# A change to a kernel

A Trainium2 kernel in raw Bass. Each change is traced through the code before it is run; then its result is given, and at the end why.

## The inputs

From the reference program:

~~~python
kernel_name = 'mk_flamingo_gated_d4_seqx_r8_d970b9'
~~~

The reference program's inputs, by name, type and shape:

~~~text
x: float32 [4, 256, 256]
ctx_512: float32 [4, 256, 64]
g_xattn: float32 [4]
g_ffn: float32 [4]
L0_xattn_Wq: float32 [64, 64]
L0_xattn_Wk: float32 [64, 64]
L0_xattn_gamma_raw: float32 []
L0_ffn_gate_w: float32 [16, 256]
L0_ffn_w13: float32 [16, 352, 256]
L0_ffn_w2: float32 [16, 256, 176]
L0_ffn_sw13: float32 [704, 256]
L0_ffn_sw2: float32 [256, 352]
L1_xattn_Wq: float32 [2048, 256]
L1_xattn_w_kc_q: float32 [16, 128, 192]
L1_xattn_w_kc_kv: float32 [16, 128, 64]
L1_xattn_W_qr: float32 [16, 192, 64]
L1_xattn_W_kr: float32 [16, 64, 64]
L1_xattn_Wo: float32 [256, 2048]
L1_ffn_w1: float32 [704, 256]
L1_ffn_w2: float32 [704, 256]
L1_ffn_w3: float32 [256, 704]
L2_xattn_Wc: float32 [256, 256]
L2_xattn_bc: float32 [256]
L2_ffn_W_base: float32 [256, 256]
L2_ffn_b_base: float32 [256]
L2_ffn_W_router: float32 [8, 256]
L2_ffn_A_w: float32 [8, 8, 256]
L2_ffn_B_w: float32 [8, 256, 8]
L3_xattn_Wq: float32 [256, 256]
L3_xattn_Wkv_expand: float32 [512, 64]
L3_xattn_Wout: float32 [256, 256]
L3_ffn_Wr: float32 [256, 8]
L3_ffn_br: float32 [8]
L3_ffn_Wd: float32 [8, 256, 16]
L3_ffn_bd: float32 [8, 16]
L3_ffn_Wu: float32 [8, 16, 256]
L3_ffn_bu: float32 [8, 256]
~~~

## The kernel

This version passes the check below. Parts that the changes do not touch are left out, as marked.

~~~python
from contextlib import ExitStack
import concourse.bass as bass
from concourse import mybir
F32 = mybir.dt.float32
BF16 = mybir.dt.bfloat16
ACT = mybir.ActivationFunctionType
ALU = mybir.AluOpType
AX = mybir.AxisListType.X
P = 128
NB = 4
S = 256
D = 256
TILES = NB * S // P
NH = 16
DC = 64
TOPK = int(S * 0.3)
E0, I0, K0 = 16, 176, 6
# ... lines 18 to 23 stand in the diff
E2, R2 = 8, 8
E3, R3 = 8, 16
LOW = -3.0e38
BONUS = 3.0 * (1.0 - 1.0 / 625.0)
# ... lines 28 to 37 stand in the diff
}
def front(phase, b):
    if phase == "latent":
# ... lines 41 to 46 left out
def attention_fills(phase):
# ... lines 48 to 50 left out
    order = sum(front(phase, 0), [])
# ... lines 52 to 61 left out
    for b in range(NB):
# ... lines 63 to 83 left out
        if ahead:
            order.append((7, "max", b + 1, 0))
            if not stacked:
                order.append((7, "turn", b + 1, 0))
        if stacked:
# ... lines 89 to 97 stand in the diff
                banks[bank].append((phase, what, b, k))
        else:
            for bank, n in FILLS[phase].items():
                banks[bank] += [(phase, b, k) for b in range(NB) for k in range(n)]
    return banks
BANK_FILLS = all_fills()
def fills_before(phase, bank):
    for n, key in enumerate(BANK_FILLS[bank]):
        if key[0] in PHASES[PHASES.index(phase):]:
            return n
    return len(BANK_FILLS[bank])
def fill(phase, bank, b, k):
    return fills_before(phase, bank) + b * FILLS[phase][bank] + k + 1
def fill_at(phase, what, b, k=0):
    for bank, keys in BANK_FILLS.items():
        if (phase, what, b, k) in keys:
            return bank, keys.index((phase, what, b, k)) + 1
    raise KeyError((phase, what, b, k))
def build(nc, a, out):
    with ExitStack() as ctx:
        def sb(name, shape, dt=F32):
            return ctx.enter_context(nc.sbuf_tensor(name, shape, dt))
        def sem(name):
            return ctx.enter_context(nc.semaphore(name))
        PS = ctx.enter_context(nc.psum_tensor("PS", [P, 8, 512], F32))
        X = sb("X", [P, TILES, D])
# ... lines 124 to 131 left out
        ident = sb("ident", [P, P])
        identb = sb("identb", [P, P], BF16)
        ones = sb("ones", [P, P])
# ... lines 135 to 138 left out
        W_g = sb("W_g", [P, 2, F0])
        W_u = sb("W_u", [P, 2, F0])
        W_d = sb("W_d", [P, CH0, D])
        W_r = sb("W_r", [P, 2, E0])
        sel_e = sb("sel_e", [3 * PART, F0], BF16)
# ... lines 144 to 147 left out
        CT = [sb(f"CT{p}", [3 * PART, S], BF16) for p in range(2)]
# ... lines 149 to 158 left out
        NW = sb("NW", [P, 2, NH * DC])
        PM = sb("PM", [P, NH // 2, D])
# ... lines 161 to 164 left out
        def areas(flat, start):
            at = [start]
            def cut(parts, *shape):
                n = 1
                for x in shape:
                    n *= x
                v = flat[0:parts, at[0]:at[0] + n]
                at[0] += n
                assert at[0] <= flat.shape[1]
                if len(shape) == 2:
                    return v.rearrange("p (a b) -> p a b", a=shape[0])
                if len(shape) == 3:
                    return v.rearrange("p (a b c) -> p a b c", a=shape[0], b=shape[1])
                return v
            return cut
        arena = sb("arena", [P, 8992])
        FG = NH // 4
        fold_w = []
# ... lines 183 to 186 left out
        W_d_flat = W_d[:, :, :].rearrange("p a b -> p (a b)")
        cut = areas(arena, 0)
# ... lines 189 to 194 left out
        cut = areas(arena, 0)
        VB = [cut(P, 2, 512) for _ in range(2)]
        cut = areas(arena, 4096 + 2048)
        OTN, OTR = cut(P, 4, S), cut(P, 4, S)
# ... lines 199 to 213 stand in the diff
                n *= x
            v = cut(parts, n // 2).bitcast(BF16)
# ... lines 216 to 218 left out
        cut = areas(W_d_flat, 0)
# ... lines 220 to 222 left out
        cut = areas(mlp_w, 0)
        KS = [half(cut, ALL_ROWS, NH, S) for _ in range(2)]
        NM3, RM = sb("NM3", [NH, 3, S], BF16), sb("RM", [NH, S])
        cut = areas(W_g[:, :, :].rearrange("p a b -> p (a b)"), 0)
# ... lines 227 to 233 left out
        cut = areas(W_u[:, :, :].rearrange("p a b -> p (a b)"), 0)
# ... lines 235 to 243 left out
        sel_den = sb("sel_den", [P, P])
        maskS = sb("maskS", [P, P], BF16)
# ... lines 246 to 252 stand in the diff
        HW = sb("HW", [P, 2, P])
        HWT = sb("HWT", [P, S])
# ... lines 255 to 259 left out
        filled = [sem(f"bank_filled{k}") for k in range(8)]
        drained = [sem(f"bank_drained{k}") for k in range(8)]
        consts_set = sem("consts_set")
        ident_ready = sem("ident_ready")
# ... lines 264 to 270 stand in the diff
        stored = sem("stored")
        v_step = sem("v_step")
# ... lines 273 to 291 stand in the diff
        exp_ready = sem("exp_ready")
        block = ctx.enter_context(nc.Block())
        def pairs(eng, body):
            with eng.Fori(0, NB // 2) as j:
                for p in range(2):
                    body(j * 2 + p, p, (j * 2 + 1) if p == 0 else (j * -2 + 2))
# ... lines 298 to 301 left out
        def _(sp):
            xv = a["x"].rearrange("(t p) d -> p t d", p=P)
            sp.dma_start(ctxT[0:DC, :], a["ctxT"]).then_inc(first_loaded, 16)
            sp.dma_start(wqk0[:, :, :], a["wqk0"]).then_inc(first_loaded, 16)
            sp.dma_start(ident[:, :], a["ident"]).then_inc(first_loaded, 16)
            sp.dma_start(gates[:, :], a["gates"]).then_inc(first_loaded, 16)
            sp.dma_start(X[:, :, :], xv).then_inc(first_loaded, 16)
            def fold_group(n):
# ... lines 310 to 338 stand in the diff
                              (wb_2, "wb_2"), (ra_2, "ra_2"), (bt_2, "bt_2"),
                              (biasb_2, "biasb_2"), (wq_3, "wq_3"), (wk_3, "wk_3"), (wv_3, "wv_3"),
# ... lines 341 to 343 left out
                sp.dma_start(dst, a[name]).then_inc(late_loaded, 16)
            def place_max(phase):
                for b in range(NB):
                    if phase == "latent":
                        bank, value = fill_at(phase, "max", b)
                        sp.wait_ge(drained[bank], value)
                        sp.dma_start(qT1[b % 2][DC:DC + 1, :, :], NMT).then_inc(max_placed, 16)
                        continue
                    sp.wait_ge(max_split, b + 1 + (NB if phase == "causal" else 0))
                    for part in range(3):
                        row = ROWS + part
                        sp.dma_start(QS[b % 2][row:row + 1, :, :], NM3[:, part, :]).then_inc(max_placed, 16)
            place_max("latent")
            sp.wait_ge(filled[6], fill("ternary", 6, NB - 1, 0))
            for p in range(2):
                sp.dma_start(KS[p][ROWS:ALL_ROWS, :, :], a["key_ones"]).then_inc(ones_set, 16)
# ... lines 360 to 362 left out
            for b in range(NB):
                sp.wait_ge(drained[6], fill("adapter", 6, b, 0))
                sp.dma_start(ov[:, 2 * b:2 * b + 2, :], X[:, 2 * b:2 * b + 2, :]).then_inc(stored, 16)
            sp.wait_ge(stored, 16 * NB)
        LATE = 16 * 18
        @block.gpsimd
        def _(pool):
            def rstd(n, first=False):
                pool.wait_ge(mv_ready, n + 1)
                if not first:
                    pool.wait_ge(xn_ready, n)
                pool.tensor_tensor(RS[:, :], MV[:, :, 1], eps[:, :], ALU.add).then_inc(g_step, 1)
# ... lines 375 to 390 stand in the diff
            def rotate(b):
                p = b % 2
                if b >= 2:
                    bank, value = fill_at("latent", "y", b - 2)
# ... lines 395 to 401 left out
                pool.tensor_tensor(v2, ctxNs[:, 2 * b:2 * b + 2, :], rn[1], ALU.mult).then_inc(kv_ready, 1)
                pool.wait_ge(kv_ready, n + 1)
                pool.tensor_tensor(r3[:, :], ctxT[0:DC, s], ropeT[:, 0, :], ALU.mult)
                pool.tensor_tensor(r4[:, :], ctxTs[:, s], ropeT[:, 1, :], ALU.mult).then_inc(kv_ready, 1)
                pool.wait_ge(kv_ready, n + 2)
                pool.tensor_tensor(VV[p][:, :, DC:2 * DC], v1, v2, ALU.add).then_inc(kv_ready, 1)
                pool.wait_ge(kv_ready, n + 3)
                pool.tensor_tensor(KR[p][0:DC, :], r3[:, :], r4[:, :], ALU.add).then_inc(kv_ready, 1)
# ... lines 410 to 418 left out
            pool.wait_ge(thr_ready, 1)
            for k, (w, c) in enumerate(((w12[:, 0:2, :], 0), (w12[:, 2:4, :], 1), (w3[:, 0:5, :], 2),
# ... lines 421 to 424 left out
                pool.tensor_scalar(less[0:parts, 0:n], wf, thr[0:parts, 1, c:c + 1], None, ALU.is_lt) \
                    .then_inc(ternary_ready, 1)
                pool.tensor_scalar(wf, wf, thr[0:parts, 0, c:c + 1], None, ALU.is_gt) \
                    .then_inc(ternary_ready, 1)
                pool.wait_ge(ternary_ready, 3 * k + 2)
                pool.tensor_tensor(wf, wf, less[0:parts, 0:n], ALU.subtract).then_inc(ternary_ready, 1)
                pool.wait_ge(ternary_ready, 3 * k + 3)
# ... lines 432 to 440 left out
        def _(act):
            act.wait_ge(first_loaded, 16 * N_FIRST)
            act.activation(TG[:, 0:8], gates[:, 0:8], ACT.Tanh)
            act.activation(TG[:, 8:9], gates[:, 8:9], ACT.Tanh, scale=0.5).then_inc(gates_ready, 1)
            act.activation(identb[:, :], ident[:, :], ACT.Copy).then_inc(ident_ready, 1)
            for k in range(2):
                act.wait_ge(qk_filled, k + 1)
                act.activation(qk0[:, k, :], PS[0:DC, 4 + 2 * k:6 + 2 * k, :].rearrange("p a b -> p (a b)"),
# ... lines 449 to 479 stand in the diff
                                          bias=NMAX[:, i:i + 1], accum_out=Z[:, i:i + 1])
                last.then_inc(drained[7], 1)
                for c in range(PAIRS0):
                    g = c % 2
                    act.wait_ge(filled[g], fill("moe", g, b, c // 2))
                    if c >= 2:
                        act.wait_ge(drained[g], fill("moe", g, b, c // 2 - 1))
                    else:
                        act.wait_ge(drained[g], fill("moe", g, b, -1))
                    if c == PAIRS0 - 1:
                        act.activation(tanh_g[0:F0 % P, g, 0:S], PS[0:F0 % P, g, 0:S], ACT.Tanh, scale=0.5) \
                            .then_inc(tanh_ready, 1)
                    else:
# ... lines 493 to 509 stand in the diff
                             (qT1[b % 2][0:DC, 2 * i + 1, :], PS[DC:P, i % 2, 0:S]))
            def turned_and_max(phase, b, turn_first):
                if turn_first:
                    xt_out(fill_at(phase, "turn", b)[1], (b + 1) % 2)
# ... lines 514 to 527 left out
            for b in range(NB):
                if b < NB - 1:
                    latent_queries(b + 1)
                for hp in range(NH // 2):
# ... lines 532 to 534 left out
                    if hp >= 2:
                        act.wait_ge(filled[6], fill_at("latent", "o", b, hp - 2)[1])
# ... lines 537 to 542 left out
            def ternary(b, p, nb):
                for k in range(CH1):
                    m = min(P, H1 - k * P)
                    act.wait_ge(filled[k % 3], fill("ternary", k % 3, b, k // 3))
                    if k >= 2:
                        act.wait_ge(drained[(k - 2) % 3], fill("ternary", (k - 2) % 3, b, (k - 2) // 3))
                    else:
                        act.wait_ge(drained[(k + 1) % 3], fill("ternary", (k + 1) % 3, b, -1))
# ... lines 551 to 617 left out
        def _(dve):
            done = [0, 0]
            parts = [0]
            def part():
                k = parts[0] % 4
                parts[0] += 1
                dve.memset(carrier[:, k:k + 1], 0.0)
            def start(at_):
                done[0], done[1] = at_, 0
            def link(ins):
                ins.then_inc(v_step, 1)
                done[1] += 1
                dve.wait_ge(v_step, done[0] + done[1])
            def loop(name, body, count):
                base = v_total[0]
                def one(b, p, nb):
                    start(base + b * count)
                    body(b, p, nb)
                    assert done[1] == count, (name, done[1])
                pairs(dve, one)
                v_total[0] = base + NB * count
                start(v_total[0])
            v_total = [0]
            def stats(b):
                link(dve.bn_stats(BN[:, 0, :], X[:, b * 2, :]))
                link(dve.bn_stats(BN[:, 1, :], X[:, b * 2 + 1, :]))
                part()
                dve.bn_aggr(MV[:, 0, :], BN[:, 0, :])
                dve.bn_aggr(MV[:, 1, :], BN[:, 1, :]).then_inc(mv_ready, 1)
            def normalise(n, b, used):
                dve.wait_ge(rstd_ready, n + 1)
                if used is not None:
                    dve.wait_ge(filled[7], used)
                for i in range(2):
                    last = dve.tensor_scalar(XN[:, i, :], X[:, b * 2 + i, :], MV[:, i, 0:1], RS[:, i:i + 1],
                                             ALU.subtract, ALU.mult)
                last.then_inc(xn_ready, 1)
            def prepare_stats(phase, b, nb):
                stats(nb)
            def prepare_norm(phase, b, nb):
                normalise(pre_no(phase, b) + NB, nb, fill(phase, 7, b, -1))
            def add_residual(phase, b, k, gate):
                dve.wait_ge(filled[6], fill(phase, 6, b, k))
                xb = X[:, bass.ds(b * 2, 2), :]
                dve.scalar_tensor_tensor(xb, PS[:, 6, :].rearrange("p (a d) -> p a d", a=2), gate, xb,
                                         ALU.mult, ALU.add).then_inc(drained[6], 1)
                dve.wait_ge(drained[6], fill(phase, 6, b, k))
# ... lines 665 to 673 left out
            link(dve.tensor_scalar(CA[:, 2:3], TG[:, 8:9], -0.5, 0.5, ALU.mult, ALU.add))
            link(dve.tensor_tensor(CA[:, 0:1], CA[:, 2:3], TG[:, 0:1], ALU.mult))
            link(dve.tensor_scalar(CA[:, 3:4], TG[:, 8:9], 0.125, 0.125, ALU.mult, ALU.add))
            link(dve.tensor_tensor(CA[:, 1:2], CA[:, 3:4], TG[:, 0:1], ALU.mult))
# ... lines 678 to 744 stand in the diff
                link(dve.tensor_tensor(CM[:, :, 0:E0], SC[:, :, 0:E0], REP[:, :, 0:E0], ALU.subtract))
                link(dve.tensor_reduce(SU[:, :], CM[:, :, 0:E0], AX, ALU.add))
                link(dve.tensor_scalar(SU[:, :], SU[:, :], 1e-20, None, ALU.add))
# ... lines 748 to 757 left out
                for c in range(PAIRS0):
# ... lines 759 to 762 left out
                    dve.scalar_tensor_tensor(gated[0:m, 0:n], tanh_g[0:m, g, 0:n], 1.0, PS[0:m, g, 0:n],
                                             ALU.add, ALU.mult).then_inc(drained[g], 1)
                    dve.wait_ge(drained[g], fill("moe", g, b, c // 2))
                    dve.wait_ge(filled[2 + g], fill("moe", 2 + g, b, c // 2))
                    dve.tensor_tensor(hidden[0:m, 0:n], gated[0:m, 0:n], PS[0:m, 2 + g, 0:n], ALU.mult) \
                        .then_inc(drained[2 + g], 1)
                    dve.wait_ge(drained[2 + g], fill("moe", 2 + g, b, c // 2))
                    dve.wait_ge(filled[4 + g], fill("moe", 4 + g, b, c // 2))
                    if c >= 2:
# ... lines 772 to 790 stand in the diff
                v_total[0] = done[0] + done[1]
                start(v_total[0])
            def prepare_next(phase, b, counted=False):
                nb = (b + 1) % NB
# ... lines 795 to 799 left out
            def output(phase, b, gate):
                bank, value = fill_at(phase, "y", b)
                dve.wait_ge(filled[bank], value)
                xb = X[:, 2 * b:2 * b + 2, :]
                dve.scalar_tensor_tensor(xb, PS[:, bank, :].rearrange("p (a d) -> p a d", a=2), gate, xb,
                                         ALU.mult, ALU.add).then_inc(drained[bank], 1)
                dve.wait_ge(drained[bank], value)
            def maximum(phase, b, h):
                bank, value = fill_at(phase, "s", b, h)
                if h == 0:
                    dve.wait_ge(filled[7], fill_at(phase, "max", b - 1)[1] if b else fills_before(phase, 7))
# ... lines 811 to 818 left out
            def divide(b, hp):
# ... lines 820 to 822 left out
                dve.tensor_tensor(OT1[:, hp, :], OT1[:, hp, :], RD[:, hp % 2, :], ALU.mult).then_inc(divided, 1)
# ... lines 824 to 839 left out
            def ternary(b, p, nb):
                dve.wait_ge(filled[6], fill("ternary", 6, b, -1))
                for k in range(CH1):
                    m = min(P, H1 - k * P)
                    dve.wait_ge(tanh1_ready, b * CH1 + k + 1)
# ... lines 845 to 954 left out
            for b in range(NB):
                start(v_total[0])
                dve.wait_ge(filled[0], fill("adapter", 0, b, 0))
# ... lines 958 to 960 left out
                dve.tensor_reduce(NMAX[:, :], LG[:, :, 0:E3], AX, ALU.max, negate=True).then_inc(nmax_ready, 1)
# ... lines 962 to 990 left out
        def _(pe):
            mm = pe.matmul
# ... lines 993 to 1003 left out
            for b in range(NB):
                for i in range(2):
# ... lines 1006 to 1049 stand in the diff
                    pe.wait_ge(drained[7], drain)
                for c in range(2):
                    for i in range(2):
                        last = pe.transpose(PS[:, 7, c * S + i * P:c * S + (i + 1) * P],
                                            XN[:, i, c * P:(c + 1) * P], ident[:, :])
                last.then_inc(filled[7], 1)
            def prepare(phase, b):
                k = FILLS[phase][7] - 1
# ... lines 1058 to 1070 stand in the diff
                                  start=c == 0, stop=c == 1)
                last.then_inc(filled[7], 1)
                def chunks(c):
# ... lines 1074 to 1091 left out
                def down(c):
                    k = 4 + c % 2
                    pe.wait_ge(drained[k], fill("moe", k, b, c // 2))
                    if c == 0:
                        pe.wait_ge(down_loaded, 16 * 2)
                        free("moe", 6, b, 0)
                    for f, e, f0, m in chunks(c):
                        for i in range(2):
                            last = mm(PS[:, 6, i * D:(i + 1) * D], H[0:m, c % 2, e, i * P:(i + 1) * P],
                                      W_d[0:m, f, :], start=f == 0 and i == 0, stop=f == CH0 - 1,
# ... lines 1102 to 1132 stand in the diff
                    pe.wait_ge(drained[bank], value)
                bank = begin(phase, "max", b)
                for i in range(2):
                    last = pe.transpose(PS[0:NH, bank, i * P:(i + 1) * P], NM[:, i, :], ident[:, :])
                last.then_inc(filled[bank], 1)
            def turned_next(phase, b):
                bank, value = fill_at(phase, "turn", b)
                turn(pre_no(phase, b) + NB, value - 1, None)
            def xt_there(phase, b):
                if b == 0:
# ... lines 1143 to 1149 stand in the diff
                    bank = begin("latent", "q", b, i)
                    for c in range(2):
                        last = mm(PS[:, bank, 0:S], NW[:, c, i * P:(i + 1) * P], XT[b % 2][:, c, :],
# ... lines 1153 to 1238 left out
            def attention(phase):
# ... lines 1240 to 1262 left out
                def stacked(b, n, kind):
                    done = 2 * b + (2 * NB if causal else 0)
# ... lines 1265 to 1433 left out
def kernel(**inputs):
# ... lines 1435 to 1463 left out
    arrays["wq1"] = groups(g["L1_xattn_Wq"].reshape(NH, P, D)).transpose(0, 2, 1, 3)
    arrays["wkq1T"] = groups(g["L1_xattn_w_kc_q"]).reshape(4, 4, P, 2, 96).transpose(0, 4, 3, 1, 2)
    arrays["wqr1T"] = groups(g["L1_xattn_W_qr"]).transpose(0, 3, 1, 2)
    arrays["wkr1T"] = groups(g["L1_xattn_W_kr"]).transpose(0, 3, 1, 2)
    arrays["wkv1"] = groups(g["L1_xattn_w_kc_kv"]).transpose(0, 2, 1, 3)
    arrays["wo1T"] = groups(g["L1_xattn_Wo"].T.reshape(NH, P, D)).transpose(0, 2, 1, 3)
# ... lines 1470 to 1476 left out
    w12 = np.concatenate([chunked(g["L1_ffn_w1"].T), chunked(g["L1_ffn_w2"].T)], axis=1)
    arrays["w12"], arrays["w3T"] = w12, g["L1_ffn_w3"].T
    def slots(rows, cols=0):
# ... lines 1480 to 1495 left out
        for block, part in enumerate(pairings[keys]):
# ... lines 1497 to 1531 left out
~~~

## The check

Each version is built for the chip and then run in the instruction-level simulator with its race detector on. The run must end, and the outputs must be finite and agree with the reference within bounds. A version can fail by a data race, a semaphore race, a deadlock, NaN or inf, wrong values, a read of memory that it has not written, or a refusal by the build. The simulator fills memory that was never written with NaN and refuses most reads of bytes that still belong to an earlier tile.

## Change 1, to the kernel above

~~~diff
--- before.py
+++ after.py
@@ -18,6 +18,7 @@
 F0 = E0 * I0 + 2 * I0
 CH0 = -(-F0 // P)
 PAIRS0 = -(-CH0 // 2)
+SLICE0 = 4 * 2 * P
 PART = E0 + 1
 H1 = 704
 CH1 = -(-H1 // P)
@@ -28,10 +29,14 @@
 KEY_HEADS = {"grouped": 4, "causal": NH}
 ROWS = 6 * 16
 ALL_ROWS = ROWS + 3
+FOLD_AT = 3
+ROUNDS_AT = {1: (0, 1), 2: (2, 3), 3: (4, 5), 4: (6,), 5: (7,), 6: (8,), 7: (9,)}
+GRAPH_AT = 9
+TURN_AT = 11
 PHASES = ["moe", "latent", "ternary", "grouped", "lora", "causal", "adapter"]
 ATTENTIONS = ("latent", "grouped", "causal")
 FILLS = {
-    "moe": {0: 7, 1: 6, 2: 7, 3: 6, 4: 7, 5: 6, 6: 1, 7: 3},
+    "moe": {0: 7, 1: 6, 2: 7, 3: 6, 4: 7, 5: 6, 6: 1},
     "ternary": {0: 2, 1: 2, 2: 2, 6: 1, 7: 1},
     "lora": {0: 1, 1: 1, 6: 1, 7: 1},
     "adapter": {0: 1, 1: 1, 6: 1, 7: 1},
@@ -89,9 +94,19 @@
             order += [(7, "den", b, 2)] + projected + [(7, "den", b, 3)]
         order.append((6 if stacked else 7, "y", b, 0))
     return order
+def moe_fills():
+    order = [("fold", 0, k) for k in range(4)] + [("graph", 0, 0), ("turn", -1, 0)]
+    for b in range(NB):
+        order += [("router", b, 0), ("combine", b, 0)]
+        if b + 1 < NB:
+            order += [("fold", b + 1, k) for k in range(4)] + [("graph", b + 1, 0)]
+        else:
+            order.append(("abs", 0, 0))
+        order.append(("turn", b, 0))
+    return [("moe",) + key for key in order]
 def all_fills():
     banks = {k: ["start"] for k in range(8)}
-    banks[7].append("first")
+    banks[7] += moe_fills()
     for phase in PHASES:
         if phase in ATTENTIONS:
             for bank, what, b, k in attention_fills(phase):
@@ -199,15 +214,12 @@
         fold_b = sb("fold_b", [96, 4, 2, DC])
         fold_c = sb("fold_c", [P, 4, DC])
         wqk0 = sb("wqk0", [DC, 2, DC])
-        cut = areas(W_d[:, :, :].rearrange("p a b -> p (a b)"), 0)
-        sim = [cut(P, 2, S) for _ in range(2)]
-        sg = [cut(P, 2, S) for _ in range(2)]
-        work = cut(P, 2, S)
-        AM = [cut(P, 2, S) for _ in range(2)]
-        qk0 = cut(DC, 2, NB * S)
-        S2 = cut(P, 2, S)
+        qk0 = areas(W_d_flat, 0)(DC, 2, NB * S)
+        mlp_w = sb("mlp_w", [P, 4 * H1 + CH1 * D])
+        cut = areas(mlp_w, 0)
+        sim = [cut(P, 2, S) for _ in range(NB)]
+        sg, work, AM, S2 = cut(P, 2, S), cut(P, 2, S), cut(P, 2, S), cut(P, 2, S)
         g8 = sb("g8", [P, 2, 8])
-        mlp_w = sb("mlp_w", [P, 4 * H1 + CH1 * D])
         def half(cut, parts, *shape):
             n = 1
             for x in shape:
@@ -246,7 +258,7 @@
         maskT = sb("maskT", [P, P], BF16)
         cut = areas(mlp_w, 0)
         w12, w3 = cut(P, 4, H1), cut(P, CH1, D)
-        absum = sb("absum", [P, 4])
+        absum, mean_w = sb("absum", [P, 4]), sb("mean_w", [P, 4])
         thr = sb("thr", [P, 2, 3])
         less = mlp_tmp[:, 0:2 * H1]
         HD = areas(arena, 0)(P, CH1, S)
@@ -264,7 +276,8 @@
         first_loaded = sem("first_loaded")
         fold_loaded = [sem(f"fold_loaded{n}") for n in range(2)]
         down_loaded = sem("down_loaded")
-        expert_loaded = sem("expert_loaded")
+        router_loaded = sem("router_loaded")
+        expert_loaded = [sem(f"expert_loaded{k}") for k in range(3)]
         rope_loaded = sem("rope_loaded")
         mlp_loaded = sem("mlp_loaded")
         late_loaded = sem("late_loaded")
@@ -273,19 +286,16 @@
         g_step = sem("g_step")
         gates_ready = sem("gates_ready")
         qk_filled, qk_copied = sem("qk_filled"), sem("qk_copied")
-        sim_filled, sim_scaled = sem("sim_filled"), sem("sim_scaled")
+        sim_filled, sim_scaled, sg_ready = sem("sim_filled"), sem("sim_scaled"), sem("sg_ready")
         masked = sem("masked")
-        turned = sem("turned")
         graph_added = sem("graph_added")
-        fold_filled, fold_copied = sem("fold_filled"), sem("fold_copied")
         mv_ready, rstd_ready, xn_ready = sem("mv_ready"), sem("rstd_ready"), sem("xn_ready")
         nmax_ready, comb_ready = sem("nmax_ready"), sem("comb_ready")
         tanh_ready, h_used = sem("tanh_ready"), sem("h_used")
         kv_ready = sem("kv_ready")
         max_placed, max_split = sem("max_placed"), sem("max_split")
         parts_ready, ones_set = sem("parts_ready"), sem("ones_set")
-        abs_ready, abs_summed, thr_ready, ternary_ready = \
-            sem("abs_ready"), sem("abs_summed"), sem("thr_ready"), sem("ternary_ready")
+        abs_ready, thr_ready, ternary_ready = sem("abs_ready"), sem("thr_ready"), sem("ternary_ready")
         tanh1_ready = sem("tanh1_ready")
         probs_used = sem("probs_used")
         norm_ready, divided = sem("norm_ready"), sem("divided")
@@ -310,29 +320,34 @@
                 for dst, name in zip(fold_w[n % 2], ("wq1", "wkq1T", "wqr1T", "wkr1T", "wkv1", "wo1T")):
                     sp.dma_start(dst, a[name][n]).then_inc(fold_loaded[n % 2], 16)
             fold_group(0)
+            sp.dma_start(W_r[:, :, :], a["w_r0"]).then_inc(router_loaded, 16)
+            sp.dma_start(sel_e[:, :], a["sel_e"]).then_inc(router_loaded, 16)
+            for k in range(3):
+                cols = slice(k * SLICE0, min((k + 1) * SLICE0, F0))
+                sp.dma_start(W_g[:, :, cols], a["w_g0"][:, :, cols]).then_inc(expert_loaded[k], 16)
+                sp.dma_start(W_u[:, :, cols], a["w_u0"][:, :, cols]).then_inc(expert_loaded[k], 16)
+                if k == 0:
+                    sp.wait_ge(sim_filled, 1)
+                    full = F0 // P
+                    sp.dma_start(W_d[:, 0:full, :], a["w_d0"][0:full * P, :].rearrange("(c p) d -> p c d", p=P)) \
+                        .then_inc(down_loaded, 16)
+                    sp.dma_start(W_d[0:F0 - full * P, full, :], a["w_d0"][full * P:F0, :]) \
+                        .then_inc(down_loaded, 16)
             fold_group(1)
-            sp.dma_start(W_r[:, :, :], a["w_r0"]).then_inc(expert_loaded, 16)
-            sp.dma_start(sel_e[:, :], a["sel_e"]).then_inc(expert_loaded, 16)
-            sp.dma_start(W_g[:, :, :], a["w_g0"]).then_inc(expert_loaded, 16)
-            sp.dma_start(W_u[:, :, :], a["w_u0"]).then_inc(expert_loaded, 16)
-            for n in range(2, FG):
-                sp.wait_ge(fold_filled, 4 * (n - 2) + 4)
-                fold_group(n)
             sp.dma_start(ctxN[:, :, :], a["ctx"].rearrange("(t p) d -> p t d", p=P)).then_inc(rope_loaded, 16)
             sp.dma_start(ctxNs[:, :, :], a["ctx_swapped"].rearrange("(t p) d -> p t d", p=P)) \
                 .then_inc(rope_loaded, 16)
             sp.dma_start(ropeN[:, :, :, :], a["ropeN"]).then_inc(rope_loaded, 16)
             sp.dma_start(ropeT[:, :, :], a["ropeT"]).then_inc(rope_loaded, 16)
+            for n in range(2, FG):
+                sp.wait_ge(filled[7], fill_at("moe", "fold", n - 2, 3)[1])
+                fold_group(n)
+            sp.wait_ge(graph_added, NB)
             sp.dma_start(w12[:, :, :], a["w12"]).then_inc(mlp_loaded, 16)
             full = H1 // P
             sp.dma_start(w3[:, 0:full, :], a["w3T"][0:full * P, :].rearrange("(c p) d -> p c d", p=P)) \
                 .then_inc(mlp_loaded, 16)
             sp.dma_start(w3[0:H1 - full * P, full, :], a["w3T"][full * P:H1, :]).then_inc(mlp_loaded, 16)
-            sp.wait_ge(graph_added, NB)
-            full = F0 // P
-            sp.dma_start(W_d[:, 0:full, :], a["w_d0"][0:full * P, :].rearrange("(c p) d -> p c d", p=P)) \
-                .then_inc(down_loaded, 16)
-            sp.dma_start(W_d[0:F0 - full * P, full, :], a["w_d0"][full * P:F0, :]).then_inc(down_loaded, 16)
             sp.wait_ge(filled[6], fill("moe", 6, NB - 1, 0))
             sp.dma_start(ctxTs, a["ctxT_swapped"]).then_inc(rope_loaded, 16)
             for dst, name in ((stack, "stack"), (wv_2, "sel_v2"), (wo_2, "wo_2"),
@@ -375,16 +390,14 @@
                 pool.wait_ge(g_step, n + 1)
                 pool.tensor_tensor(RS[:, :], RS[:, :], neg_half[:, :], ALU.pow).then_inc(rstd_ready, 1)
             pool.wait_ge(consts_set, 1)
-            def graph(b, p, nb):
-                rstd(b, first=True)
-            pairs(pool, graph)
-            rstd(NB)
+            rstd(0, first=True)
+            for n in range(1, 2 * NB + 1):
+                rstd(n)
             BASE = NB
             def prepare(phase):
                 def body(b, p, nb):
                     rstd(pre_no(phase, b) + BASE)
                 return body
-            pairs(pool, prepare("moe"))
             pool.wait_ge(rope_loaded, 16 * 5)
             pool.wait_ge(first_loaded, 16 * N_FIRST)
             pool.wait_ge(consts_set, 1)
@@ -449,31 +462,35 @@
                                ACT.Copy).then_inc(qk_copied, 1)
             act.wait_ge(sim_filled, 1)
             for b in range(NB):
-                p = b % 2
-                if b >= 2:
-                    act.wait_ge(graph_added, b - 1)
-                src = PS[:, b, :].rearrange("p (a b) -> p a b", a=2)
-                act.activation(sim[p], src, ACT.Copy, scale=0.0625)
-                act.activation(sg[p], src, ACT.Tanh, scale=0.03125).then_inc(sim_scaled, 1)
-                n = 4 * b
-                act.wait_ge(fold_filled, n + 1)
-                act.activation(fold_b[:, :, :, :], PS[0:96, 6, :].rearrange("p (h c d) -> p h c d", h=4, c=2),
-                               ACT.Copy).then_inc(fold_copied, 1)
-                act.wait_ge(fold_filled, n + 2)
-                act.activation(fold_c[:, :, :], PS[:, 7, 0:4 * DC].rearrange("p (h d) -> p h d", h=4),
-                               ACT.Copy).then_inc(fold_copied, 1)
-                act.wait_ge(fold_filled, n + 3)
-                act.activation(NW[:, :, n * DC:(n + 4) * DC], PS[:, 6, :].rearrange("p (c n) -> p c n", c=2),
-                               ACT.Copy).then_inc(fold_copied, 1)
-                act.wait_ge(fold_filled, n + 4)
-                act.activation(PM[:, 2 * b:2 * b + 2, :], PS[:, 7, :].rearrange("p (h d) -> p h d", h=2),
-                               ACT.Copy).then_inc(fold_copied, 1)
+                act.activation(sim[b], PS[:, b, :].rearrange("p (a b) -> p a b", a=2), ACT.Copy, scale=0.0625) \
+                    .then_inc(sim_scaled, 1)
+            def edge_gates(b):
+                act.wait_ge(sim_scaled, b + 1)
+                if b:
+                    act.wait_ge(masked, b)
+                act.activation(sg, sim[b], ACT.Tanh, scale=0.5).then_inc(sg_ready, 1)
+            def evacuate(phase, what, b, k, *copies):
+                bank, value = fill_at(phase, what, b, k)
+                act.wait_ge(filled[bank], value)
+                for dst, src in copies:
+                    last = act.activation(dst, src, ACT.Copy)
+                last.then_inc(drained[bank], 1)
+            def fold_out(n, k):
+                dst, src = [(fold_b[:, :, :, :], PS[0:96, 7, :].rearrange("p (h c d) -> p h c d", h=4, c=2)),
+                            (fold_c[:, :, :], PS[:, 7, 0:4 * DC].rearrange("p (h d) -> p h d", h=4)),
+                            (NW[:, :, 4 * n * DC:(4 * n + 4) * DC], PS[:, 7, :].rearrange("p (c n) -> p c n", c=2)),
+                            (PM[:, 2 * n:2 * n + 2, :], PS[:, 7, :].rearrange("p (h d) -> p h d", h=2))][k]
+                evacuate("moe", "fold", n, k, (dst, src))
+            edge_gates(0)
+            for k in range(4):
+                fold_out(0, k)
             def xt_out(value, p):
                 act.wait_ge(filled[7], value)
                 act.activation(XT[p][:, :, :], PS[:, 7, :].rearrange("p (c s) -> p c s", c=2), ACT.Copy) \
                     .then_inc(drained[7], 1)
-            xt_out(fills_before("moe", 7), 0)
-            def moe(b, p, nb):
+            xt_out(fill_at("moe", "turn", -1)[1], 0)
+            for b in range(NB):
+                p = b % 2
                 act.wait_ge(nmax_ready, b + 1)
                 for i in range(2):
                     last = act.activation(EX[:, i, :], PS[:, 7, i * E0:(i + 1) * E0], ACT.Exp,
@@ -493,17 +510,14 @@
                         act.activation(tanh_g[:, g, :], PS[:, g, :], ACT.Tanh, scale=0.5) \
                             .then_inc(tanh_ready, 1)
                     if c == 1:
-                        act.wait_ge(filled[7], fill("moe", 7, b, 1))
-                        act.activation(CT[p][:, :], PS[0:3 * PART, 7, 0:P].bitcast(BF16), ACT.Copy) \
-                            .then_inc(drained[7], 1)
-                xt_out(fill("moe", 7, b, 2), 1 - p)
-            pairs(act, moe)
-            def evacuate(phase, what, b, k, *copies):
-                bank, value = fill_at(phase, what, b, k)
-                act.wait_ge(filled[bank], value)
-                for dst, src in copies:
-                    last = act.activation(dst, src, ACT.Copy)
-                last.then_inc(drained[bank], 1)
+                        evacuate("moe", "combine", b, 0, (CT[p][:, :], PS[0:3 * PART, 7, 0:P].bitcast(BF16)))
+                    if b + 1 < NB:
+                        if c == 2:
+                            edge_gates(b + 1)
+                        if FOLD_AT <= c < FOLD_AT + 4:
+                            fold_out(b + 1, c - FOLD_AT)
+                    if c == TURN_AT:
+                        xt_out(fill_at("moe", "turn", b)[1], 1 - p)
             def latent_queries(b):
                 for i in range(NH // 2):
                     evacuate("latent", "q", b, i, (qT1[b % 2][0:DC, 2 * i, :], PS[0:DC, i % 2, 0:S]),
@@ -678,67 +692,81 @@
             link(dve.tensor_scalar(CA[:, 2:3], TG[:, 5:6], 0.5, None, ALU.mult))
             v_total[0] = 5
             rounds = (TOPK - 1) // 8
-            def graph(b, p, nb):
-                stats(b)
-                dve.wait_ge(sim_scaled, b + 1)
-                n = 0
-                for r in range(rounds + 1):
-                    cur = sim[p] if r == 0 else work
-                    part()
+            def graph_round(b, r):
+                if r == 0:
+                    dve.wait_ge(sim_scaled, b + 1)
+                cur = sim[b] if r == 0 else work
+                for i in range(2):
+                    last = dve.max(g8[:, i, :], cur[:, i, :])
+                link(last)
+                if r < rounds:
                     for i in range(2):
-                        last = dve.max(g8[:, i, :], cur[:, i, :])
+                        last = dve.match_replace(work[:, i, :], g8[:, i, :], cur[:, i, :], LOW)
                     link(last)
-                    if r < rounds:
-                        part()
-                        for i in range(2):
-                            last = dve.match_replace(work[:, i, :], g8[:, i, :], cur[:, i, :], LOW)
-                        link(last)
-                link(dve.tensor_scalar(sg[p], sg[p], 1.0, None, ALU.add))
+            def graph_mask(b):
+                dve.wait_ge(sg_ready, b + 1)
+                link(dve.tensor_scalar(sg, sg, 1.0, None, ALU.add))
                 kth = (TOPK - 1) % 8
                 for i in range(2):
-                    last = dve.scalar_tensor_tensor(AM[p][:, i, :], sim[p][:, i, :], g8[:, i, kth:kth + 1],
-                                                    sg[p][:, i, :], ALU.is_ge, ALU.mult)
+                    last = dve.scalar_tensor_tensor(AM[:, i, :], sim[b][:, i, :], g8[:, i, kth:kth + 1],
+                                                    sg[:, i, :], ALU.is_ge, ALU.mult)
                 last.then_inc(masked, 1)
-                normalise(b, b, None)
-                dve.wait_ge(xn_ready, b + 1)
-                xb = X[:, bass.ds(b * 2, 2), :]
+                dve.wait_ge(masked, b + 1)
+            def graph_norm(b):
+                normalise(2 * b, b, fill_at("moe", "turn", b - 2)[1] if b else None)
+                dve.wait_ge(xn_ready, 2 * b + 1)
+                xb = X[:, 2 * b:2 * b + 2, :]
                 link(dve.scalar_tensor_tensor(xb, XN[:, :, :], CA[:, 0:1], xb, ALU.mult, ALU.add))
-                dve.wait_ge(masked, b + 1)
-                dve.wait_ge(turned, b + 1)
-                link(dve.tensor_tensor(S2, AM[p], PS[:, 4 + p, :].rearrange("p (a s) -> p a s", a=2),
-                                       ALU.add))
+            def graph_add(b):
+                bank, value = fill_at("moe", "graph", b)
+                dve.wait_ge(filled[bank], value)
+                dve.tensor_tensor(S2, AM, PS[:, bank, :].rearrange("p (a s) -> p a s", a=2), ALU.add) \
+                    .then_inc(drained[bank], 1)
+                dve.wait_ge(drained[bank], value)
+                xb = X[:, 2 * b:2 * b + 2, :]
                 dve.scalar_tensor_tensor(xb, S2, CA[:, 1:2], xb, ALU.mult, ALU.add).then_inc(graph_added, 1)
                 dve.wait_ge(graph_added, b + 1)
-            loop("graph", graph, 2 + 2 * rounds + 1 + 1 + 2)
+            start(v_total[0])
             stats(0)
-            normalise(NB, 0, None)
-            dve.wait_ge(mlp_loaded, 16 * 3)
-            link(dve.memset(absum[:, :], 0.0))
-            dve.tensor_reduce(absum[:, 0:1], w12[:, 0:2, :].rearrange("p a b -> p (a b)"), AX, ALU.add,
-                              apply_absolute_value=True)
-            dve.tensor_reduce(absum[:, 1:2], w12[:, 2:4, :].rearrange("p a b -> p (a b)"), AX, ALU.add,
-                              apply_absolute_value=True)
-            dve.tensor_reduce(absum[:, 2:3], w3[:, 0:5, :].rearrange("p a b -> p (a b)"), AX, ALU.add,
-                              apply_absolute_value=True)
-            dve.tensor_reduce(absum[0:H1 - 5 * P, 3:4], w3[0:H1 - 5 * P, 5, :], AX, ALU.add,
-                              apply_absolute_value=True).then_inc(abs_ready, 1)
-            v_total[0] = done[0] + done[1]
+            for r in range(rounds + 1):
+                graph_round(0, r)
+            graph_mask(0)
+            graph_norm(0)
+            graph_add(0)
+            stats(0)
+            normalise(1, 0, None)
             dve.wait_ge(consts_set, 1)
-            def moe(b, p, nb):
-                dve.wait_ge(filled[7], fill("moe", 7, b, 0))
+            def weight_sums():
+                dve.wait_ge(mlp_loaded, 16 * 3)
+                link(dve.memset(absum[:, :], 0.0))
+                for k, w in enumerate((w12[:, 0:2, :], w12[:, 2:4, :], w3[:, 0:5, :])):
+                    dve.tensor_reduce(absum[:, k:k + 1], w.rearrange("p a b -> p (a b)"), AX, ALU.add,
+                                      apply_absolute_value=True)
+                dve.tensor_reduce(absum[0:H1 - 5 * P, 3:4], w3[0:H1 - 5 * P, 5, :], AX, ALU.add,
+                                  apply_absolute_value=True).then_inc(abs_ready, 1)
+            def thresholds():
+                bank, value = fill_at("moe", "abs", 0)
+                dve.wait_ge(filled[bank], value)
+                dve.tensor_copy(mean_w[:, :], PS[:, bank, 0:4]).then_inc(drained[bank], 1)
+                dve.wait_ge(drained[bank], value)
+                link(dve.tensor_tensor(mean_w[:, 2:3], mean_w[:, 2:3], mean_w[:, 3:4], ALU.add))
+                link(dve.tensor_scalar(mean_w[:, 0:3], mean_w[:, 0:3], 1.0 / (H1 * D), 1e-8, ALU.mult, ALU.add))
+                dve.tensor_scalar(thr[:, 0, :], mean_w[:, 0:3], 0.5, None, ALU.mult)
+                dve.tensor_scalar(thr[:, 1, :], mean_w[:, 0:3], -0.5, None, ALU.mult).then_inc(thr_ready, 1)
+            for b in range(NB):
+                bank, value = fill_at("moe", "router", b)
+                dve.wait_ge(filled[bank], value)
                 dve.tensor_reduce(NMAX[:, :], PS[:, 7, 0:2 * E0].rearrange("p (a e) -> p a e", a=2), AX, ALU.max,
                                   negate=True).then_inc(nmax_ready, 1)
-                dve.wait_ge(drained[7], fill("moe", 7, b, 0))
+                dve.wait_ge(drained[bank], value)
                 link(dve.reciprocal(RZ[:, :], Z[:, :]))
                 for i in range(2):
                     last = dve.tensor_scalar(SC[:, i, 0:E0], EX[:, i, :], RZ[:, i:i + 1], None, ALU.mult)
                 link(last)
-                part()
                 for i in range(2):
                     last = dve.max(T8[:, i, :], SC[:, i, 0:E0])
                 link(last)
                 link(dve.memset(T8[:, :, K0:8], LOW))
-                part()
                 for i in range(2):
                     last = dve.match_replace(REP[:, i, :], T8[:, i, :], SC[:, i, :], 0.0)
                 link(last)
@@ -772,19 +800,29 @@
                         dve.wait_ge(h_used, b * (PAIRS0 - 1) + c - 1)
                     dve.tensor_tensor(H[0:m, g, :, :].rearrange("p a s -> p (a s)")[:, 0:n], hidden[0:m, 0:n],
                                       PS[0:m, 4 + g, 0:n], ALU.mult).then_inc(drained[4 + g], 1)
-                    if c == 8:
-                        prepare_stats("moe", b, nb)
-                    if c == 10:
-                        prepare_norm("moe", b, nb)
+                    if b + 1 < NB:
+                        if c == 0:
+                            stats(b + 1)
+                        for r in ROUNDS_AT.get(c, ()):
+                            graph_round(b + 1, r)
+                        if c == 4:
+                            graph_norm(b + 1)
+                        if c == 7:
+                            graph_mask(b + 1)
+                        if c == GRAPH_AT - 1:
+                            graph_add(b + 1)
+                    else:
+                        if c == 2:
+                            weight_sums()
+                        if c == GRAPH_AT - 1:
+                            thresholds()
+                    if c == GRAPH_AT - 1:
+                        stats((b + 1) % NB)
+                    if c == GRAPH_AT:
+                        normalise(2 * b + 3 if b + 1 < NB else 2 * NB, (b + 1) % NB,
+                                  fill_at("moe", "turn", b - 1)[1])
                 add_residual("moe", b, 0, TG[:, 4:5])
-            loop("moe", moe, 15)
-            dve.wait_ge(abs_summed, 1)
-            link(dve.tensor_copy(less[:, 0:4], PS[:, 7, 0:4]))
-            link(dve.tensor_tensor(less[:, 2:3], less[:, 2:3], less[:, 3:4], ALU.add))
-            link(dve.tensor_scalar(less[:, 0:3], less[:, 0:3], 1.0 / (H1 * D), 1e-8, ALU.mult, ALU.add))
-            link(dve.tensor_scalar(thr[:, 0, :], less[:, 0:3], 0.5, None, ALU.mult))
-            dve.tensor_scalar(thr[:, 1, :], less[:, 0:3], -0.5, None, ALU.mult).then_inc(thr_ready, 1)
-            v_total[0] += 4
+            v_total[0] = done[0] + done[1]
             def sequence():
                 start(v_total[0])
             def sequence_end():
@@ -1006,44 +1044,40 @@
                     last = mm(PS[:, b, i * S:(i + 1) * S], qk0[:, 0, (2 * b + i) * P:(2 * b + i + 1) * P],
                               qk0[:, 1, b * S:(b + 1) * S], start=True, stop=True)
             last.then_inc(sim_filled, 1)
-            for b in range(NB):
-                n = 4 * b
-                wq1, wkq1T, wqr1T, wkr1T, wkv1, wo1T = fold_w[b % 2]
-                pe.wait_ge(fold_loaded[b % 2], 16 * 6 * (b // 2 + 1))
-                if b:
-                    pe.wait_ge(fold_copied, n)
+            def begin(phase, what, b, k=0):
+                bank, value = fill_at(phase, what, b, k)
+                pe.wait_ge(drained[bank], value - 1)
+                return bank
+            def fold(n, k):
+                wq1, wkq1T, wqr1T, wkr1T, wkv1, wo1T = fold_w[n % 2]
+                if k == 0:
+                    pe.wait_ge(fold_loaded[n % 2], 16 * 6 * (n // 2 + 1))
+                begin("moe", "fold", n, k)
                 for h in range(4):
+                    if k == 3:
+                        q = DC * (h % 2)
+                        last = mm(PS[q:q + DC, 7, (h // 2) * S:(h // 2 + 1) * S], wkv1[:, h, :],
+                                  wo1T[:, h, :], start=True, stop=True)
+                        continue
                     for c in range(2):
-                        last = mm(PS[0:96, 6, (h * 2 + c) * DC:(h * 2 + c + 1) * DC],
-                                  wqr1T[:, h, c * 96:(c + 1) * 96], wkr1T[:, h, :],
-                                  start=True, stop=True)
-                last.then_inc(fold_filled, 1)
-                pe.wait_ge(fold_copied, n + 1)
-                for h in range(4):
-                    for c in range(2):
-                        last = mm(PS[:, 7, h * DC:(h + 1) * DC], wkq1T[:, c, h, :], fold_b[:, h, c, :],
-                                  start=c == 0, stop=c == 1)
-                last.then_inc(fold_filled, 1)
-                pe.wait_ge(fold_copied, n + 2)
-                for h in range(4):
-                    for c in range(2):
-                        last = mm(PS[:, 6, c * S + h * DC:c * S + (h + 1) * DC],
-                                  wq1[:, h, c * P:(c + 1) * P], fold_c[:, h, :], start=True, stop=True)
-                last.then_inc(fold_filled, 1)
-                for h in range(4):
-                    q = DC * (h % 2)
-                    last = mm(PS[q:q + DC, 7, (h // 2) * S:(h // 2 + 1) * S], wkv1[:, h, :],
-                              wo1T[:, h, :], start=True, stop=True)
-                last.then_inc(fold_filled, 1)
+                        if k == 0:
+                            last = mm(PS[0:96, 7, (h * 2 + c) * DC:(h * 2 + c + 1) * DC],
+                                      wqr1T[:, h, c * 96:(c + 1) * 96], wkr1T[:, h, :], start=True, stop=True)
+                        elif k == 1:
+                            last = mm(PS[:, 7, h * DC:(h + 1) * DC], wkq1T[:, c, h, :], fold_b[:, h, c, :],
+                                      start=c == 0, stop=c == 1)
+                        else:
+                            last = mm(PS[:, 7, c * S + h * DC:c * S + (h + 1) * DC],
+                                      wq1[:, h, c * P:(c + 1) * P], fold_c[:, h, :], start=True, stop=True)
+                last.then_inc(filled[7], 1)
+            def graph_turn(b):
                 pe.wait_ge(masked, b + 1)
-                if b >= 2:
-                    pe.wait_ge(graph_added, b - 1)
-                p = b % 2
+                bank = begin("moe", "graph", b)
                 for m in range(2):
                     for i in range(2):
-                        last = pe.transpose(PS[:, 4 + p, m * S + i * P:m * S + (i + 1) * P],
-                                            AM[p][:, i, m * P:(m + 1) * P], ident[:, :])
-                last.then_inc(turned, 1)
+                        last = pe.transpose(PS[:, bank, m * S + i * P:m * S + (i + 1) * P],
+                                            AM[:, i, m * P:(m + 1) * P], ident[:, :])
+                last.then_inc(filled[bank], 1)
             def turn(n, drain, value):
                 pe.wait_ge(xn_ready, n + 1)
                 if drain is not None:
@@ -1058,13 +1092,16 @@
                 turn(pre_no(phase, b) + NB, fill(phase, 7, b, k - 1), None)
             def free(phase, k, b, n):
                 pe.wait_ge(drained[k], fill(phase, k, b, n - 1))
-            pe.wait_ge(fold_copied, 16)
-            turn(NB, None, None)
-            pe.wait_ge(graph_added, NB)
-            pe.wait_ge(expert_loaded, 16 * 4)
+            for k in range(4):
+                fold(0, k)
+            graph_turn(0)
+            turn(1, fill_at("moe", "graph", 0)[1], None)
+            pe.wait_ge(sim_scaled, NB)
+            pe.wait_ge(router_loaded, 16 * 2)
             pe.wait_ge(ident_ready, 1)
-            def moe(b, p, nb):
-                free("moe", 7, b, 0)
+            for b in range(NB):
+                p = b % 2
+                begin("moe", "router", b)
                 for i in range(2):
                     for c in range(2):
                         last = mm(PS[:, 7, i * E0:(i + 1) * E0], XT[p][:, c, i * P:(i + 1) * P], W_r[:, c, :],
@@ -1102,31 +1139,36 @@
                                       skip_group_check=True)
                     last.then_inc(h_used if c < PAIRS0 - 1 else filled[6], 1)
                 for c in range(PAIRS0):
+                    if b == 0 and c % 4 == 0 and c < 12:
+                        pe.wait_ge(expert_loaded[c // 4], 16 * 2)
                     up(c)
                     if c == 1:
                         pe.wait_ge(comb_ready, b + 1)
-                        free("moe", 7, b, 1)
+                        begin("moe", "combine", b)
                         turned_w = PS[:, 7, 0:P].bitcast(BF16)
                         for i in range(2):
                             last = pe.transpose(turned_w[:, i * P:(i + 1) * P], C3[:, i, :], identb[:, :])
                         last.then_inc(filled[7], 1)
-                        pe.wait_ge(drained[7], fill("moe", 7, b, 1))
+                        bank, value = fill_at("moe", "combine", b)
+                        pe.wait_ge(drained[bank], value)
                     if c >= 1:
                         weights(c - 1)
                     if c >= 2:
                         down(c - 2)
+                    if b + 1 < NB and FOLD_AT <= c < FOLD_AT + 4:
+                        fold(b + 1, c - FOLD_AT)
+                    if c == GRAPH_AT and b + 1 < NB:
+                        graph_turn(b + 1)
+                    elif c == GRAPH_AT:
+                        pe.wait_ge(abs_ready, 1)
+                        bank = begin("moe", "abs", 0)
+                        mm(PS[:, bank, 0:4], ones[:, :], absum[:, :], start=True, stop=True) \
+                            .then_inc(filled[bank], 1)
+                    if c == TURN_AT:
+                        turn(2 * b + 3 if b + 1 < NB else 2 * NB, fill_at("moe", "turn", b)[1] - 1, None)
                 weights(PAIRS0 - 1)
                 down(PAIRS0 - 2)
-                prepare("moe", b)
                 down(PAIRS0 - 1)
-            pairs(pe, moe)
-            pe.wait_ge(abs_ready, 1)
-            pe.wait_ge(drained[7], fills_before("latent", 7))
-            mm(PS[:, 7, 0:4], ones[:, :], absum[:, :], start=True, stop=True).then_inc(abs_summed, 1)
-            def begin(phase, what, b, k=0):
-                bank, value = fill_at(phase, what, b, k)
-                pe.wait_ge(drained[bank], value - 1)
-                return bank
             def turned_max(phase, b):
                 for h in (NH - 2, NH - 1):
                     bank, value = fill_at(phase, "s", b, h)
@@ -1143,7 +1185,6 @@
                     pe.wait_ge(drained[7], fills_before(phase, 7))
                 else:
                     pe.wait_ge(drained[7], fill_at(phase, "turn", b - 1)[1])
-            pe.wait_ge(thr_ready, 1)
             def latent_queries(b):
                 xt_there("latent", b)
                 for i in range(NH // 2):
~~~

### Trace

1. Hunks in order.
 - Constants: `SLICE0` = 1024, `FOLD_AT` 3, `ROUNDS_AT`, `GRAPH_AT` 9, `TURN_AT` 11; `FILLS["moe"]` loses bank 7.
 - `moe_fills` lists bank 7's fills.
 - SBUF: of the graph tiles `qk0` alone still overlays `W_d`; `sim` x4, `sg`, `work`, `AM`, `S2` overlay `mlp_w`; `mean_w` is new.
 - Semaphores: `router_loaded`, `expert_loaded[3]`, `sg_ready` added; `turned`, `fold_filled`, `fold_copied`, `abs_summed` removed.
 - SP: expert weights sliced, `W_d` early, rope loads before fold groups 2 and 3, `mlp_w` loads after `graph_added`.
 - Pool: nine static `rstd` calls.
 - ACT: all `sim` copies up front, then folds, edge gates and `xt_out` inside the moe loop.
 - DVE: graph work split over the moe loop; `weight_sums` and `thresholds` moved in.
 - PE: folds, graph transposes and the abs matmul share bank 7; `thr_ready` wait removed.

2. Sizes. F0 = 16*176 + 352 = 3168, CH0 = 25, PAIRS0 = 13, so c runs 0..12 and every named slot exists. The `mlp_w` overlay needs 4*512 + 4*512 = 4096 floats; it has 4*704 + 6*256 = 4352. `qk0` takes 2048 of 6400. Growth is one [P,4] tile.

3. Does bank 7's list match PE's issue order? Keys: start, fold 0..3, graph 0, turn -1, router 0, combine 0, fold(1) x4, graph 1, turn 0, and so on. PE issues four folds, `graph_turn(0)`, `turn(1, ...)`, then per batch router, combine at c=1, folds at c=3..6, graph or abs at c=9, turn at c=11. The orders agree. Fold 0 has value 2 and waits for drained 1, the "start" count. Each fill has one `filled[7]` increment and one drain: ACT for fold, router, combine and turn; DVE for graph and abs. Each next fill waits for the previous drain, so two engines' increments cannot stand in for each other.

4. Could the slots form a cycle? DVE at c=8 waits in `graph_add` for PE's `graph_turn`, issued at c=9. Before it PE does up(9), which needs drains from c=7; weights(8), bank 4, c=6; and down(7), H from c=7. All come from DVE work already done. `masked` comes from c=7 and the fold 3 drain from ACT at c=6, whose buffer wait is DVE c=4. For b=3, `thresholds` at c=8 waits for abs at PE c=9, while `weight_sums` ran at c=2. Turn at c=11 needs DVE c=9 and the c=8 drain. No cycle appears.

5. Counts of statistics. Two `stats(0)` calls give n=0,1. Batch b adds n=2b+2 at c=0 and n=2b+3 at c=8; b=3 only adds 8. `normalise` uses 0, 1, then 2(b+1), 2b+3, and 8. Pool runs n=0..8, waiting `mv_ready` n+1 and `xn_ready` n. Nine calls equal the old 4+1+4, so later phases keep their numbers.

6. Is XN overwritten while PE transposes it? `graph_norm(b+1)` waits for turn b-1, the last PE reader; its own reader is on DVE and linked. The c=9 `normalise` follows that. XT[1-p] is written after turn b is filled, behind PE's reads of the previous batch. The Trainium skill's PSUM page states that matmuls start and complete in program order, which covers this.

7. DVE chains. `rounds` = 75//8 = 9, and `ROUNDS_AT` covers 0..9 by c=7, before `graph_mask`. kth = 3. Every `max` and `match_replace` pair is followed by `link`. The skill's VectorE page warns that DRAIN does not protect a same-engine read after write; here `link`, `masked`, `graph_added` and `drained` waits stand between dependent operations. The removed `part()` writes only `carrier`. `v_total` starts at 5, five links on CA, and ends as `done[0] + done[1]`.

8. Single buffers. `sg`: ACT's `edge_gates(b)` waits `masked` >= b, after the previous mask. The scale gives 0.5*0.0625 = 0.03125, as before. `AM`: the rewrite at c=7 follows the previous `graph_add`, which waited for PE's transposes. `fold_b` and `fold_c` are rewritten after later folds filled, so the reads are over. `mlp_w` is loaded after `graph_added` reaches 4, past every reader of `sim`, `sg`, `work`, `AM` and `S2`.

9. Early loads. `W_d` is written after `sim_filled`, attached to the last reader of `qk0`. `expert_loaded[0..2]` are waited for at c=0, 4, 8 with 32 each; c=12 covers columns 3072:3168, inside slice 2. PE waits `down_loaded` 32 in down(0). `fold_group(2)` waits for fold(0, 3) filled and reuses the slot safely; `fold_group(3)` waits for fold(1, 3), issued at c=6 of b=0 with group 1 already loaded. Rope loads no longer follow fold waits, but the old code already issued them without waiting for folds 2 and 3 or moe.

10. Banks 0-3 hold the similarities. PE waits `sim_scaled` NB before moe, so ACT's reads finish before `up` writes. Later `edge_gates` reads SBUF. Folds move to bank 7, leaving bank 6's accumulation untouched through c=12.

11. The removed `thr_ready` wait: DVE copies bank 7 to `mean_w` and drains it, and the next fill (turn 3) waits for that value. Pool still waits `thr_ready`. `less` is no longer used by DVE.

12. Do `fold_w` buffers, now live during moe, share bytes with moe scratch (`H`, `tanh_g`, `gated`, `hidden`)? Those declarations are among the left-out lines, so this cannot be decided; the printed arena views are VB, OTN/OTR and HD, all of later phases.

13. Forecast: the riskiest new access is the load of `mlp_w` over the graph tiles, closed by `sp.wait_ge(graph_added, NB)`; next is the PE and DVE crossing at c=8/9, closed by step 4. The remaining doubt is the unseen placement of fold weights against moe scratch. A pass is expected.

Verdict before the run: it passes the check (chance of passing: 73 in 100).

### Result

The version read memory that it had not written, or went out of bounds.

~~~text
RuntimeError: Attempt to read data for sbuf tensor W_g (id: 23) accessed memory that's uninitialized
~~~

## Trying a fix

The message says that a read of `W_g` met bytes never written; it gives no columns. `cols` runs from `k * SLICE0` to `min((k + 1) * SLICE0, F0)` for k = 0, 1, 2. With `SLICE0` = 1024 the slices end at 1024, 2048 and 3072, so `min` never selects `F0` = 3168. Columns 3072 to 3167 are loaded nowhere; the old whole-tensor load covered them. At 256 columns a pair they belong to c = 12, the last `up`, contrary to step 9, which put them inside slice 2. `W_u` uses the same `cols` and has the same hole. A repair must load the tail before c = 12. Ending slice 2 at `F0` mends both tensors and keeps the three semaphores and the waits at c = 0, 4 and 8.

~~~diff
--- before.py
+++ after.py
@@ -324,5 +324,5 @@
             sp.dma_start(sel_e[:, :], a["sel_e"]).then_inc(router_loaded, 16)
             for k in range(3):
-                cols = slice(k * SLICE0, min((k + 1) * SLICE0, F0))
+                cols = slice(k * SLICE0, (k + 1) * SLICE0 if k < 2 else F0)
                 sp.dma_start(W_g[:, :, cols], a["w_g0"][:, :, cols]).then_inc(expert_loaded[k], 16)
                 sp.dma_start(W_u[:, :, cols], a["w_u0"][:, :, cols]).then_inc(expert_loaded[k], 16)
~~~

The slices become 0:1024, 1024:2048 and 2048:3168, which cover every column of `W_g` and `W_u`. Each semaphore still receives two increments of 16, and the wait at c = 8 for slice 2 precedes c = 12. No space or count changes. The remaining risk is a fault that the early stop hid: the later batches of folds and graph work, the weight sums, or the unseen placement of `fold_w` against moe scratch. A pass is likelier than not. Chance of passing: 80 in 100.

The patched version passed the check.

The run confirms the wider last slice: the check passes, so no fault that it tests for lay hidden behind the stop; the patched version was not run on a chip. The patch cures the fault. Pairs 8 to 11 now also wait for 96 columns that pair 12 alone uses. The matmuls of `up` are among the left-out lines; that pair 12 is the reader follows from 256 columns a pair and from `tanh_g[0:F0 % P, g, 0:S]`, whose 96 rows at `c == PAIRS0 - 1` match the tail. Another place to mend is a fourth slice, with its own semaphore and a wait at c = 12.

## Why change 1 failed

The deciding rule comes from the check and the code: bytes must be written before they are read. Before the change, one load of `W_g[:, :, :]` and one of `W_u[:, :, :]` covered every column. The wait on `expert_loaded[2]` counts two DMAs, not columns, so it passed with the tail missing. A chip would be harmed too (not run): the matmuls would use whatever those bytes held.

The trace in hindsight. Step 9 went wrong. It says "c=12 covers columns 3072:3168, inside slice 2". The range of c = 12 is right, but the end of slice 2 was never worked out. The step took it for granted that three slices reach `F0`, and `min` looks like a clamp to the end.

Steps 1 and 2 together had the needed numbers: `SLICE0` = 1024, F0 = 3168, PAIRS0 = 13. Three slices of four pairs cover 12 pairs and leave the thirteenth out. The guard `c % 4 == 0 and c < 12` shows the same edge: pair 12 would belong to a fourth slice, for which no load exists.

Step 13 then placed the remaining doubt on fold weights against moe scratch, which has no bearing on this failure.

To carry over. When one whole-tensor load is split into a fixed number of slices, write out the last slice's end and compare it with the tensor's full extent and the last reader's range. A semaphore count that is met shows that the DMAs finished, not that they cover every column.
